# Node projection phase rebuilt as an unrolled, deeper-buffered pipeline with the bias added on VectorE, plus one more row buffer in the output phase

A Trainium2 kernel in raw Bass, reviewed for correctness before it was run.

## The reference

~~~python
import numpy as np
import jax
import jax.numpy as jnp
def _softmax(x, axis=-1):
    return jax.nn.softmax(x, axis=axis)
def _gelu(x):
    return jax.nn.gelu(x, approximate=True)
def _silu(x):
    return jax.nn.silu(x)
def _sigmoid(x):
    return jax.nn.sigmoid(x)
def _layernorm(x, axis=-1, eps=1e-05):
    m = jnp.mean(x, axis=axis, keepdims=True)
    v = jnp.var(x, axis=axis, keepdims=True)
    return (x - m) / jnp.sqrt(v + eps)
def _scatter_add(tgt, idx, src, axis=0):
    return tgt.at[idx].add(src)
def _segment_sum(src, seg, n):
    return jax.ops.segment_sum(src, seg, n)
kernel_name = 'mk_gnn_resnorm_d1_gnn_r8_62e729'
def setup_inputs(seed: int=0):
    np.random.seed(seed)
    _w = jnp.asarray
    def _rec_inputs():
        import jax
        import jax.numpy as jnp
        _gk = jax.random.key(seed)
        x = 7.22e-05 + 1 * jax.random.normal(jax.random.fold_in(_gk, 1), (6250, 256), jnp.float32)
        src = jax.random.randint(jax.random.fold_in(_gk, 2), (200000,), 0, 6250, jnp.int32)
        dst = jnp.minimum((6250 * jax.random.uniform(jax.random.fold_in(_gk, 3), (200000,)) ** 2.0).astype(jnp.int32), 49999)
        _o = jnp.argsort(dst, stable=True)
        src = src[_o]
        dst = dst[_o]
        edge_attr_5 = jax.random.uniform(jax.random.fold_in(_gk, 11), (200000, 5), jnp.float32, 0.0, 99.9996)
        node_type_19 = jax.random.randint(jax.random.fold_in(_gk, 13), (6250,), 0, 19, jnp.int32)
        return (x, src, dst, edge_attr_5, node_type_19)
    x, src, dst, edge_attr_5, node_type_19 = _rec_inputs()
    def _L0_gnn_setup():
        import jax, jax.numpy as jnp
        import numpy as np
        N = 4096
        E = 16384
        IN = 256
        OUT = 256
        TD = 32
        H = 4
        T = 19
        PROJ = OUT - 2 * TD
        DK = (OUT - TD) // H
        SQRT_DK = float(np.sqrt(DK))
        LN_EPS = 1e-05
        def time_emb(t, w, b):
            return jnp.cos(jnp.log(t + 1.0)[:, None] * w[None, :] + b[None, :])
        def typed_linear(x, W, b, node_type):
            out = jnp.zeros((x.shape[0], W.shape[2]), x.dtype)
            for t in range(W.shape[0]):
                out = jnp.where((node_type == t)[:, None], x @ W[t] + b[t], out)
            return out
        def seg_softmax(att, idx, n):
            m = jax.ops.segment_max(att, idx, num_segments=n)
            e = jnp.exp(att - m[idx])
            s = jax.ops.segment_sum(e, idx, num_segments=n)
            return e / (s[idx] + 1e-16)
        key = jax.random.key(seed)
        ks = jax.random.split(key, 8)
        x = jax.random.normal(ks[0], (N, IN), jnp.float32)
        node_type = jax.random.randint(ks[1], (N,), 0, T, jnp.int32)
        edge_index = jax.random.randint(ks[2], (2, E), 0, N, jnp.int32)
        times = jax.random.uniform(ks[3], (E, 3), jnp.float32, 0.0, 100.0)
        edge_attr = jnp.concatenate([times, node_type[edge_index[0]][:, None].astype(jnp.float32), node_type[edge_index[1]][:, None].astype(jnp.float32)], axis=1)
        s = 0.02
        Wk = jax.random.normal(ks[4], (T, IN, PROJ), jnp.float32) * s
        Wq = jax.random.normal(ks[5], (T, IN, PROJ), jnp.float32) * s
        Wv = jax.random.normal(ks[6], (T, IN, PROJ), jnp.float32) * s
        bk = jnp.zeros((T, PROJ), jnp.float32)
        bq = jnp.zeros((T, PROJ), jnp.float32)
        bv = jnp.zeros((T, PROJ), jnp.float32)
        Wa = jax.random.normal(ks[7], (T, 2 * OUT, IN), jnp.float32) * s
        ba = jnp.zeros((T, IN), jnp.float32)
        gamma = jnp.ones((T, IN), jnp.float32)
        beta = jnp.zeros((T, IN), jnp.float32)
        w_time = jnp.asarray(1.0 / 10 ** np.linspace(0, 1.5, TD), jnp.float32)
        b_time = jnp.zeros((TD,), jnp.float32)
        return dict(x=x, node_type=node_type, edge_index=edge_index, edge_attr=edge_attr, Wk=Wk, bk=bk, Wq=Wq, bq=bq, Wv=Wv, bv=bv, Wa=Wa, ba=ba, gamma=gamma, beta=beta, w_time=w_time, b_time=b_time)
    _L0_gnn_all = _L0_gnn_setup()
    _L0_gnn_in = {k: v for k, v in _L0_gnn_all.items() if k in ('Wk', 'bk', 'Wq', 'bq', 'Wv', 'bv', 'Wa', 'ba', 'gamma', 'beta', 'w_time', 'b_time')}
    del _L0_gnn_all
    return {'x': x, 'src': src, 'dst': dst, 'edge_attr_5': edge_attr_5, 'node_type_19': node_type_19, 'L0_gnn_Wk': _L0_gnn_in['Wk'], 'L0_gnn_bk': _L0_gnn_in['bk'], 'L0_gnn_Wq': _L0_gnn_in['Wq'], 'L0_gnn_bq': _L0_gnn_in['bq'], 'L0_gnn_Wv': _L0_gnn_in['Wv'], 'L0_gnn_bv': _L0_gnn_in['bv'], 'L0_gnn_Wa': _L0_gnn_in['Wa'], 'L0_gnn_ba': _L0_gnn_in['ba'], 'L0_gnn_gamma': _L0_gnn_in['gamma'], 'L0_gnn_beta': _L0_gnn_in['beta'], 'L0_gnn_w_time': _L0_gnn_in['w_time'], 'L0_gnn_b_time': _L0_gnn_in['b_time']}
def reference(x, src, dst, edge_attr_5, node_type_19, L0_gnn_Wk, L0_gnn_bk, L0_gnn_Wq, L0_gnn_bq, L0_gnn_Wv, L0_gnn_bv, L0_gnn_Wa, L0_gnn_ba, L0_gnn_gamma, L0_gnn_beta, L0_gnn_w_time, L0_gnn_b_time):
    import jax
    import jax.numpy as jnp
    def _L0_gnn_ref(x, node_type, edge_index, edge_attr, Wk, bk, Wq, bq, Wv, bv, Wa, ba, gamma, beta, w_time, b_time):
        import jax, jax.numpy as jnp
        import numpy as np
        N = 4096
        E = 16384
        IN = 256
        OUT = 256
        TD = 32
        H = 4
        T = 19
        PROJ = OUT - 2 * TD
        DK = (OUT - TD) // H
        SQRT_DK = float(np.sqrt(DK))
        LN_EPS = 1e-05
        def time_emb(t, w, b):
            return jnp.cos(jnp.log(t + 1.0)[:, None] * w[None, :] + b[None, :])
        def typed_linear(x, W, b, node_type):
            out = jnp.zeros((x.shape[0], W.shape[2]), x.dtype)
            for t in range(W.shape[0]):
                out = jnp.where((node_type == t)[:, None], x @ W[t] + b[t], out)
            return out
        def seg_softmax(att, idx, n):
            m = jax.ops.segment_max(att, idx, num_segments=n)
            e = jnp.exp(att - m[idx])
            s = jax.ops.segment_sum(e, idx, num_segments=n)
            return e / (s[idx] + 1e-16)
        row, col = (edge_index[0], edge_index[1])
        n = x.shape[0]
        K = typed_linear(x, Wk, bk, node_type)
        Q = typed_linear(x, Wq, bq, node_type)
        V = typed_linear(x, Wv, bv, node_type)
        e0 = time_emb(edge_attr[:, 0], w_time, b_time)
        e1 = time_emb(edge_attr[:, 1], w_time, b_time)
        e2 = time_emb(edge_attr[:, 2], w_time, b_time)
        def edge_msgs(Kn, Qn, Vn, ek, eq):
            k = jnp.concatenate([Kn, ek], axis=1).reshape(-1, H, DK)
            q = jnp.concatenate([Qn, eq], axis=1).reshape(-1, H, DK)
            att = jnp.einsum('ehd,ed->eh', k, q.sum(axis=1)) / SQRT_DK
            v = jnp.concatenate([Vn, ek], axis=1).reshape(-1, H, DK)
            return (att, v)
        att, v = edge_msgs(K[row], Q[col], V[row], e1, e2)
        att_i, v_i = edge_msgs(K[col], Q[row], V[col], e2, e1)
        att = seg_softmax(att, col, n)
        att_i = seg_softmax(att_i, row, n)
        res = (v * att[:, :, None]).reshape(-1, H * DK)
        res = jnp.concatenate([res, e0], axis=1)
        res_i = (v_i * att_i[:, :, None]).reshape(-1, H * DK)
        res_i = jnp.concatenate([res_i, e0], axis=1)
        agg = jax.ops.segment_sum(res, col, num_segments=n) + jax.ops.segment_sum(res_i, row, num_segments=n)
        h = jnp.concatenate([agg, agg], axis=1)
        o = typed_linear(h, Wa, ba, node_type)
        y = o + x
        mu = y.mean(axis=-1, keepdims=True)
        var = y.var(axis=-1, keepdims=True)
        yn = (y - mu) / jnp.sqrt(var + LN_EPS)
        return yn * gamma[node_type] + beta[node_type]
    edge_index = jnp.stack([src, dst])
    x = _layernorm(x + _L0_gnn_ref(x, node_type_19, edge_index, edge_attr_5, L0_gnn_Wk, L0_gnn_bk, L0_gnn_Wq, L0_gnn_bq, L0_gnn_Wv, L0_gnn_bv, L0_gnn_Wa, L0_gnn_ba, L0_gnn_gamma, L0_gnn_beta, L0_gnn_w_time, L0_gnn_b_time), axis=-1)
    return x
_drawn_inputs = setup_inputs
def setup_inputs(seed=0):
    import zlib
    import numpy as np
    out = dict(_drawn_inputs(seed))
    spreads = {'L0_gnn_bk': (0.0, 0.8),
     'L0_gnn_bq': (0.0, 0.8),
     'L0_gnn_bv': (0.0, 0.8),
     'L0_gnn_ba': (0.0, 0.8),
     'L0_gnn_gamma': (1.0, 0.2),
     'L0_gnn_beta': (0.0, 0.1),
     'L0_gnn_b_time': (0.0, 0.1)}
    factors = {'L0_gnn_Wk': 8.0, 'L0_gnn_Wq': 8.0, 'L0_gnn_Wv': 8.0}
    for name, (base, spread) in spreads.items():
        noise = np.random.default_rng([zlib.crc32(name.encode()), seed]).standard_normal(out[name].shape)
        drawn = base * np.exp(spread * noise) if base else spread * noise
        out[name] = jnp.asarray(drawn.astype(out[name].dtype))
    for name, factor in factors.items():
        out[name] = (out[name] * factor).astype(out[name].dtype)
    return out
~~~

## The kernel before

This version passed the check below.

Parts that the change does not touch are left out, as marked.

~~~python
import math
from contextlib import ExitStack
import numpy as np
import concourse.bass as bass
from concourse import mybir
F32 = mybir.dt.float32
BF16 = mybir.dt.bfloat16
F16 = mybir.dt.float16
I32 = mybir.dt.int32
ALU = mybir.AluOpType
ACT = mybir.ActivationFunctionType
AX = mybir.AxisListType.X
P = 128
MAGIC = 12582912.0
LOW = -1.0e38
PAD_LO = 128.0
LN_EPS = 1e-05
class Sizes:
    def __init__(self, x, dst, Wk, Wa, w_time):
        self.N, self.IN = x.shape
        self.E = dst.shape[0]
        self.T, _, self.PROJ = Wk.shape
# ... lines 23 to 63 left out
def chain(eng, sem, base=0):
# ... lines 65 to 69 left out
    return link, n
def bc(ap, axis, count):
    shape = list(ap.shape)
    shape.insert(axis, count)
    return ap.unsqueeze(axis).broadcast_to(shape)
class Scope:
# ... lines 76 to 78 left out
    def sb(self, name, shape, dt=F32):
        return self.ctx.enter_context(self.nc.sbuf_tensor(f"{self.tag}_{name}", shape, dt))
    def pb(self, name, shape=(P, 512), dt=F32):
        return self.ctx.enter_context(self.nc.psum_tensor(f"{self.tag}_{name}", list(shape), dt))
    def sem(self, name):
        self.held.append(self.nc.alloc_semaphore(f"{self.tag}_{name}"))
# ... lines 85 to 109 left out
            link, _ = chain(dve, s_dve)
            dve.wait_ge(s_pool, 3)
            link(nc.vector.tensor_copy(k.ident_b[:], k.ident[:]))
            link(nc.vector.tensor_copy(k.ramp[:], ramp_i[:]))
            link(nc.vector.tensor_copy(k.ramp16[:], bc(k.ramp[:], 2, 16)))
def projection_weights(nc, k, S, w, Wk, bk, Wq, bq, Wv, bv):
    KO = S.KW + S.DK
    for c in range(S.KC):
        r = slice(c * P, (c + 1) * P)
        nc.scalar.dma_start(w.Wqr[:, c, :, :], Wq[:, r, :].rearrange("t p n -> p t n")).then_inc(w.s_w, 16)
        nc.scalar.dma_start(w.W[:, c, :, 0:S.PROJ], Wv[:, r, :].rearrange("t p n -> p t n")).then_inc(w.s_w, 16)
        nc.scalar.dma_start(w.W[:, c, :, KO:S.TW], Wk[:, r, :].rearrange("t p n -> p t n")).then_inc(w.s_w, 16)
    nc.scalar.dma_start(w.bias[:, :, 0:S.PROJ], bv.unsqueeze(0)).then_inc(w.s_w, 16)
    nc.scalar.dma_start(w.bias[:, :, KO:S.TW], bk.unsqueeze(0)).then_inc(w.s_w, 16)
    nc.scalar.dma_start(w.bqr[:], bq.unsqueeze(0)).then_inc(w.s_w, 16)
def group_nodes(nc, k, S, ntype, slots, w, *params):
    T, NO, CN, NTT, N = S.T, S.NO, S.CN, S.NTT, S.N
    RN = N - CN * P
    per = 512 // NO
    parts = [(t, min(t + per, T)) for t in range(0, T, per)]
    with ExitStack() as ctx:
        s = Scope(nc, ctx, "group")
        ty = s.sb("ty", [P, NO], I32)
        ids = s.sb("ids", [P, NO], I32)
        none = s.sb("none", [P, NTT], I32)
        one = s.sb("one", [P, T, NO])
        col = s.sb("col", [P, T, NO])
# ... lines 137 to 151 left out
        NIN = 16 * ((CN > 0) + (RN > 0))
        @block.sync
        def _(sp):
# ... lines 155 to 157 left out
            if RN:
                sp.dma_start(ty[0:RN, CN:CN + 1], ntype[CN * P:N].unsqueeze(1)).then_inc(s_in, 16)
            sp.wait_ge(s_none, 1)
            sp.dma_start(slots.rearrange("(p c) o -> p (c o)", p=P), none[:]).then_inc(s_n, 16)
            sp.wait_ge(s_scat, 16 * NO)
            sp.dma_start(k.nodes[:], slots.rearrange("(p c) o -> p (c o)", p=P)).then_inc(s_out, 16)
            sp.wait_ge(s_out, 16)
        @block.scalar
# ... lines 166 to 168 left out
        def _(pool):
# ... lines 170 to 177 left out
            for c in range(NO):
                nc.gpsimd.indirect_dma_start(slots, bass.IndirectOffsetOnAxis(addr[:, c:c + 1], 0), ids[:, c:c + 1], None,
                                             bounds_check=last_slot, oob_is_err=False).then_inc(s_scat, 16)
            pool.wait_ge(s_scat, 16 * NO)
        @block.tensor
# ... lines 183 to 191 left out
        def _(dve):
# ... lines 193 to 197 left out
            link(nc.vector.tensor_scalar(inval[:], ty[:], float(T), float(1 << 20), ALU.is_ge, ALU.mult))
            nc.vector.tensor_tensor(one[:], bc(ty[:], 1, T), bc(k.ramp[:, 0:T], 2, NO), ALU.is_equal).then_inc(s_one, 1)
            dve.wait_ge(s_sum, 1)
            for n, (a, b) in enumerate(parts):
# ... lines 202 to 230 left out
            link(nc.vector.tensor_scalar(k.ttype[:], tt[:], -1.0, None, ALU.add))
def tile_types(nc, k, S, eng, n):
    _, types = nc.values_load_multi_w_load_instructions(
        k.ttype[0:1, bass.ds(n * S.B, S.B)], engines=[eng.engine], min_val=0, max_val=S.T - 1,
        skip_runtime_bounds_check_because="a tile's type")
    return types
def in_turns(eng, count, body):
    if count > 2:
        with eng.Fori(0, count // 2 - 1) as i:
            body(2 * i, 0, i, True)
            body(2 * i + 1, 1, i, True)
    body(count - 2, 0, count // 2 - 1, True)
    body(count - 1, 1, count // 2 - 1, False)
def project(nc, k, S, x, w, table, joint):
    H, DK, PROJ, T, KC, B, NBT, N, IN = S.H, S.DK, S.PROJ, S.T, S.KC, S.B, S.NBT, S.N, S.IN
    TAIL = PROJ - (H - 1) * DK
    WN, QO = S.TW, S.KW
    KO = QO + DK
    with ExitStack() as ctx:
        s = Scope(nc, ctx, "proj")
        W, Wqr, bias, bqr, s_w = w.W, w.Wqr, w.bias, w.bqr, w.s_w
        idx = [s.sb(f"idx{h}", [P, B], I32) for h in range(2)]
        xr = [s.sb(f"xr{h}", [P, B, IN]) for h in range(2)]
        xT = s.sb("xT", [P, B, IN])
        kv = [s.sb(f"kv{h}", [P, B, WN]) for h in range(2)]
        pT = [s.pb(f"pT{n}", [P, 2, IN]) for n in range(2)]
        pP = [s.pb(f"pP{n}") for n in range(B)]
        s_wq, s_clr, s_idx, s_xT, s_xTc, s_p, s_kv, s_turn, s_dve, s_x = [
            s.sem(n) for n in ("wq", "clr", "idx", "xT", "xTc", "p", "kv", "turn", "dve", "x")]
        s_g = [s.sem(f"g{h}") for h in range(2)]
        s_sc = [s.sem(f"sc{h}") for h in range(2)]
        block = ctx.enter_context(nc.Block())
        @block.sync
        def _(sp):
            sp.dma_start(joint[:, S.OUT:], x).then_inc(s_x, 16)
            for h in range(2):
                sp.wait_ge(s_sc[h], 16 * B * (NBT // 2))
            sp.wait_ge(s_x, 16)
        @block.gpsimd
        def _(pool):
            last_node = nc.gpsimd.to_reg(N - 1)
            def gather_x(n, h):
                pool.wait_ge(s_idx, n + 1)
                pool.sem_inc(s_turn, 1)
                for j in range(B):
                    nc.gpsimd.indirect_dma_start(xr[h][:, j, :], None, x, bass.IndirectOffsetOnAxis(idx[h][:, j:j + 1], 0),
                                                 bounds_check=last_node, oob_is_err=False).then_inc(s_g[h], 16)
            def body(n, h, turn, more):
                if more:
                    gather_x(n + 1, 1 - h)
                pool.wait_ge(s_kv, n + 1)
                pool.sem_inc(s_turn, 1)
                for j in range(B):
                    nc.gpsimd.indirect_dma_start(table, bass.IndirectOffsetOnAxis(idx[h][:, j:j + 1], 0), kv[h][:, j, :], None,
                                                 bounds_check=last_node, oob_is_err=False).then_inc(s_sc[h], 16)
            nc.gpsimd.memset(xr[1][:], 0.0)
            nc.gpsimd.memset(xr[0][:], 0.0).then_inc(s_clr, 1)
            pool.wait_ge(s_clr, 1)
            gather_x(0, 0)
            in_turns(pool, NBT, body)
        @block.vector
        def _(dve):
            link, _ = chain(dve, s_dve)
            dve.wait_ge(s_w, 16 * (3 * KC + 3))
            for to, of in ((W, Wqr), (bias, bqr)):
                lead = [slice(None)] * (len(of.shape) - 1)
                def q(a, b):
                    return of[tuple(lead + [slice(a, b)])]
                def o(a, b):
                    return to[tuple(lead + [slice(QO + a, QO + b)])]
                link(nc.vector.tensor_tensor(o(0, DK), q(0, DK), q(DK, 2 * DK), ALU.add))
                link(nc.vector.tensor_tensor(o(0, DK), o(0, DK), q(2 * DK, 3 * DK), ALU.add))
                link(nc.vector.tensor_tensor(o(0, TAIL), o(0, TAIL), q(3 * DK, PROJ), ALU.add))
            nc.vector.memset(bias[:, :, PROJ:QO], 0.0)
            nc.vector.memset(W[:, :, :, PROJ:QO], 0.0).then_inc(s_wq, 1)
        @block.tensor
        def _(pe):
            pe.wait_ge(s_wq, 1)
            def body(n, h, turn, more):
                types = tile_types(nc, k, S, nc.tensor, n)
                pe.wait_ge(s_g[h], 16 * B * (turn + 1))
                pe.wait_ge(s_xTc, 2 * n)
                for j in range(B):
                    for c in range(KC):
                        last = nc.tensor.transpose(pT[j // 2][:, j % 2, c * P:(c + 1) * P], xr[h][:, j, c * P:(c + 1) * P], k.ident[:])
                    if j % 2:
                        last.then_inc(s_xT, 1)
                pe.wait_ge(s_kv, n)
                for j in range(B):
                    if j % 2 == 0:
                        pe.wait_ge(s_xTc, 2 * n + j // 2 + 1)
                    for c in range(KC):
                        nc.tensor.matmul(pP[j][:, 0:WN], xT[:, j, c * P:(c + 1) * P],
                                         W[:].rearrange("p c t n -> p c (t n)")[:, c, bass.ds(types[j] * WN, WN)],
                                         start=(c == 0), stop=False)
                    nc.tensor.matmul(pP[j][:, 0:WN], k.ones[0:1, :], bias[:].rearrange("p t n -> p (t n)")[:, bass.ds(types[j] * WN, WN)],
                                     start=False, stop=True).then_inc(s_p, 1)
            in_turns(pe, NBT, body)
        @block.scalar
        def _(act):
            def stage(n, h, turn):
                act.wait_ge(s_sc[h], 16 * B * turn)
                nc.scalar.activation(idx[h][:], k.nodes[:, bass.ds(n * B, B)], ACT.Copy).then_inc(s_idx, 1)
            def body(n, h, turn, more):
                if more:
                    stage(n + 1, 1 - h, turn + h)
                for j in range(2):
                    act.wait_ge(s_xT, 2 * n + j + 1)
                    act.wait_ge(s_p, n * B)
                    nc.scalar.activation(xT[:, 2 * j:2 * j + 2, :], pT[j][:], ACT.Copy).then_inc(s_xTc, 1)
                act.wait_ge(s_sc[h], 16 * B * turn)
                for j in range(B):
                    act.wait_ge(s_p, n * B + j + 1)
                    last = nc.scalar.activation(kv[h][:, j, :], pP[j][:, 0:WN], ACT.Copy)
                last.then_inc(s_kv, 1)
            stage(0, 0, 0)
            in_turns(act, NBT, body)
def one_hots(nc, S, k, oh_lo, oh_hi, piece, ramp_hi, par, col):
    for d in range(2):
        nc.vector.tensor_tensor(oh_lo[:, par, d], bc(piece[:, d, 0, bass.ds(col, S.SG)], 1, P), k.ramp16[:], ALU.is_equal)
        last = nc.vector.tensor_tensor(oh_hi[:, par, d], bc(piece[:, d, 1, bass.ds(col, S.SG)], 1, S.NO), ramp_hi[:], ALU.is_equal)
    return last
def sort_edges(nc, k, S, src, dst, edge_attr, recs, otile1, bys):
    CT, SG, NO = S.CT, S.SG, S.NO
    with ExitStack() as ctx:
        s = Scope(nc, ctx, "sort")
        k.padslot = s.sb("padslot", [P, S.NPC], I32)
        own = s.sb("own", [P, 2, CT])
        piece = s.sb("piece", [P, 2, 2, CT], BF16)
# ... lines 360 to 370 left out
def count_owners(nc, k, S, src, dst, edge_attr, recs, otile1, own, piece, inval, ln, ramp_hi, oh_lo, oh_hi, tri, sel, block4, base):
    CT, CE, REST, SG, NO, NT, NPC = S.CT, S.CE, S.REST, S.SG, S.NO, S.NT, S.NPC
    NG = CT // SG
    LN = S.LN
    TC = -(-NT // 4)
    assert TC <= 512
    with ExitStack() as ctx:
# ... lines 378 to 404 left out
        def _(sp):
            sp.wait_ge(s_c, 1)
            for d, a in enumerate((dst, src)):
                sp.dma_start(raw[:, d, 0:CE], a[0:CE * P].rearrange("(p c) -> p c", p=P)).then_inc(s_in, 16)
                if REST:
                    sp.dma_start(raw[0:REST, d, CE:CE + 1], a[CE * P:].unsqueeze(1)).then_inc(s_in, 16)
            sp.wait_ge(s_c, 2)
            sp.dma_start(ea[:, 0:CE, :], edge_attr[0:CE * P, :].rearrange("(p c) f -> p c f", p=P)).then_inc(s_ea, 16)
# ... lines 413 to 510 left out
        def _(pe):
            pe.wait_ge(s_c, 3)
            nc.tensor.matmul(pH[0][:, 0:LN * NO], zero[:, 0:P], zero[:], start=True, stop=True)
            nc.tensor.matmul(pH[1][:, 0:LN * NO], zero[:, 0:P], zero[:], start=True, stop=True).then_inc(s_h, 1)
            with pe.Fori(0, NG // 2) as i:
                for par in range(2):
# ... lines 517 to 522 left out
            for d in range(2):
                pe.wait_ge(s_hc, d + 1)
                nc.tensor.matmul(pO[0][:, 0:NO], k.below[:], tot[:, d, :], start=True, stop=True)
                nc.tensor.matmul(pO[1][:, 0:NO], k.ones[:], tot[:, d, :], start=True, stop=True).then_inc(s_o, 1)
                pe.wait_ge(s_oc, d + 1)
                for n in range(4):
# ... lines 529 to 531 left out
def place_edges(nc, k, S, recs, bys, own, piece, inval, ln, ramp_hi, oh_lo, oh_hi, tri, sel, block4, base):
    CT, SG, NO, NT, REC, LN = S.CT, S.SG, S.NO, S.NT, S.REC, S.LN
    NG = CT // SG
    U = 4
    LO = LN * NO
    assert S.NPC > NG
    with ExitStack() as ctx:
# ... lines 539 to 568 left out
        def _(act):
            def stage(g, par):
                nc.scalar.activation(own_g[:, par], own[:, :, bass.ds(g * SG, SG)], ACT.Copy)
                nc.scalar.activation(piece_g[:, par, 0:4 * SG].rearrange("p (d a t) -> p d a t", d=2, a=2), piece[:, :, :, bass.ds(g * SG, SG)], ACT.Copy).then_inc(s_stage, 1)
            def transposed(n, u):
                act.wait_ge(s_tps, n + 1)
                nc.scalar.activation(t_lo[:, u % 2], pT[:], ACT.Copy).then_inc(s_tlo, 1)
            def counters(d, n):
                act.wait_ge(s_cnt[d], n + 1)
                nc.scalar.activation(whole[:, d, :], pC[d][:, 0:LO], ACT.Copy, scale=1.0 / 512, bias=MAGIC).then_inc(s_whole, 1)
                act.wait_ge(s_whole, 2 * n + d + 1)
                nc.scalar.activation(cur[:, d, 0, :], whole[:, d, :], ACT.Copy, scale=128.0, bias=-128.0 * MAGIC).then_inc(s_cur[d], 1)
            act.wait_ge(s_addr, 1)
            stage(0, 0)
            transposed(0, 0)
            for d in range(2):
                counters(d, 0)
            def body(g, par, i, more):
                if more:
                    act.wait_ge(s_addr, g + 1)
# ... lines 589 to 593 left out
                nc.scalar.activation(rec[:, par, :, S.LO], piece[:, 0, 0, bass.ds(g * SG, SG)], ACT.Copy)
                nc.scalar.activation(rec[:, par, :, S.SRC], own[:, 1, bass.ds(g * SG, SG)], ACT.Copy).then_inc(s_rec, 1)
                for u in range(U):
                    if u < U - 1:
# ... lines 598 to 603 left out
        def _(pe):
# ... lines 605 to 614 left out
            def spread(g, par, u):
                pe.wait_ge(s_rows, g + 1)
                for b in range(2):
                    pe.wait_ge(s_eq[b], U * g + u)
                    nc.tensor.matmul(pB[b][:], sel[:, u % 2 * 4 + u // 2 * 2 + b, :], rows[:, par],
                                     start=True, stop=True).then_inc(s_b[b], 1)
            def look_up(g, par, u):
                d, n = u % 2, U * g + u
# ... lines 623 to 635 left out
            for d in range(2):
                nc.tensor.matmul(pC[d][:, 0:LO], k.ident[:], base[:, d].rearrange("p l o -> p (l o)"), start=True, stop=True).then_inc(s_cnt[d], 1)
            owner_rows(0, 0)
            transposes(0, 0, 0)
            spread(0, 0, 0)
            def body(g, par, i, more):
                for u in range(U):
                    if u < U - 1:
# ... lines 644 to 655 left out
        def _(dve):
# ... lines 657 to 662 left out
            PER = 5
            def owner_rows(g, par):
                dve.wait_ge(s_rowp, g + 1)
                nc.vector.tensor_tensor(rows[:, par], bc(pR[0:64, 0, :], 1, 4), block4[:], ALU.mult).then_inc(s_rows, 1)
            def low_parts(d, n):
                dve.wait_ge(s_cur[d], n + 1)
# ... lines 669 to 672 left out
            for d in range(2):
                low_parts(d, 0)
            def body(g, par, i, more):
                link, n_link = chain(dve, s_link, g * PER)
                for u in range(U):
# ... lines 678 to 732 left out
def angle_table(nc, k, S, s, w_time, b_time, blk):
    G, TD, REC = S.G, S.TD, S.REC
# ... lines 735 to 761 left out
def exchange(nc, k, S, w_time, b_time, table, recs, spill, mid, runs, bys):
    NT, G, DK, PROJ, TD, H, NO, N, RC, REC = S.NT, S.G, S.DK, S.PROJ, S.TD, S.H, S.NO, S.N, S.RC, S.REC
    NS = NT // G
    GW = 2 * PROJ + DK
    KE = PROJ + TD
    VK = 2 * PROJ
    QT = DK - TD
    F3 = 3 * TD
    HG = G // 2
    XT = HG * F3
    RW = TD + S.TW + TD
    RQ = TD + S.KW
    R = 3
    PER = 12
    TAIL = NS - NS // PER * PER
    NOW = S.NOW
    assert TAIL >= 4
    with ExitStack() as ctx:
# ... lines 780 to 809 left out
        NTAB = 16 * 3 * (1 + (NO > 1))
# ... lines 811 to 1047 left out
def softmax(nc, k, S, d, att_d, keys, alpha_d, mid=None, bys=None):
    TP, SPn, H, NT2 = S.TP, S.SP, S.H, S.NT2
    C = TP * P
    SCALE = 1.0 / math.sqrt(S.DK)
    with ExitStack() as ctx:
# ... lines 1053 to 1075 left out
        NIN = 1 + 2 * (SPn > 1)
        @block.sync
        def _(sp):
# ... lines 1079 to 1081 left out
            if SPn > 1:
                with nc.allow_non_contiguous_dma(reason="one word of each partition"):
                    sp.dma_start(key[1:SPn, 0:1], kv[0:SPn * C].rearrange("(p c) -> p c", p=SPn)[0:SPn - 1, C - 1:C]).then_inc(s_in, 16)
                    sp.dma_start(key[0:SPn - 1, C + 1:C + 2], kv[0:SPn * C].rearrange("(p c) -> p c", p=SPn)[1:SPn, 0:1]).then_inc(s_in, 16)
            for h in range(H):
                sp.dma_start(a[:, h, :].rearrange("p (t e) -> p t e", e=P),
                             att_d[0:SPn * TP, h, :].rearrange("(p t) e -> p t e", p=SPn)).then_inc(s_a, 16)
            for h in range(H):
                sp.wait_ge(s_exp, h + 1)
                sp.dma_start(alpha_d[0:SPn * TP, h, :].rearrange("(p t) e -> p t e", p=SPn),
                             a[:, h, :].rearrange("p (t e) -> p t e", e=P)).then_inc(s_x, 16)
            nz = 0
            while nz * P < w * H:
                rest = alpha_d[SPn * TP:NT2, :, :].rearrange("t h e -> (t h) e")
                r = min(P, w * H - nz * P)
                sp.dma_start(rest[nz * P:nz * P + r, :], zero[0:r, :]).then_inc(s_x, 16)
                nz += 1
            sp.wait_ge(s_x, 16 * (H + nz))
        @block.tensor
        def _(pe):
            for f in range(2):
                pe.wait_ge(s_c, f + 1)
                nc.tensor.transpose(pE[0:H, f * P:f * P + SPn], ends[:, f, :], k.ident[0:SPn, 0:SPn]).then_inc(s_t, 1)
            for n in range(2):
                pe.wait_ge(s_c, 3 + n)
                nc.tensor.transpose(pE[0:H, 0:SPn], ends[:, 2, :], k.ident[0:SPn, 0:SPn]).then_inc(s_t, 1)
                pe.wait_ge(s_e, n + 1)
                src = carry[:, 0:SPn] if n % 2 == 0 else carry[:, 2:SPn + 2]
                nc.tensor.transpose(pF[0:SPn, 0:H], src, k.ident[0:H, 0:H]).then_inc(s_f, 1)
        @block.gpsimd
        def _(pool):
            if bys is not None:
                last_slot = nc.gpsimd.to_reg(P * S.NT - 1)
                for n in range(S.AHEAD):
                    pool.wait_ge(s_pb[n % 8], 16 * (n // 8 + 1))
                    pool.sem_inc(s_turn, 1)
                    for t in range(S.LATER):
                        forward(nc, S, pb[n % 8], t, bys, last_slot).then_inc(s_sc[n % 8], 16)
                for n in range(8):
                    pool.wait_ge(s_sc[n], 16 * S.LATER * (S.AHEAD // 8))
        @block.scalar
        def _(act):
            if bys is not None:
                for n in range(S.AHEAD):
                    if n >= 8:
                        act.wait_ge(s_sc[n % 8], 16 * S.LATER * (n // 8))
                    nc.scalar.dma_start(pb[n % 8][:], mid[:, n * S.G + S.NOW:(n + 1) * S.G, :]).then_inc(s_pb[n % 8], 16)
            for h in range(H):
# ... lines 1130 to 1172 left out
def to_runs(nc, k, S, s, d, crd, keys, att_d, load=None):
    NT, H, NB = S.NT, S.H, S.NB
    NK = -(-NB * 32 // P)
# ... lines 1176 to 1232 left out
    def _(act):
# ... lines 1234 to 1238 left out
        for n, bs in enumerate(loads):
            act.wait_ge(s_t, n + 1)
            nc.scalar.activation(attT[:, bs[0]:bs[0] + len(bs), :], pA[n % 2][:, 0:len(bs), :], ACT.Copy).then_inc(s_c, 1)
def weights(nc, k, S, d, alpha_d, al, tiles=None, of=None):
    NB, H = S.NB, S.H
    with ExitStack() as ctx2:
# ... lines 1245 to 1266 left out
        def _(act):
            for n, bs in enumerate(loads):
                act.wait_ge(s_t, n + 1)
                nc.scalar.activation(al[:, bs[0] * 32:(bs[-1] + 1) * 32, :].rearrange("p t h -> p (t h)"),
                                     pA[n % 2][:, 0:len(bs), :].rearrange("p b e -> p (b e)"), ACT.Copy).then_inc(s_c, 1)
def aggregate(nc, k, S, s2, d, rows_v, head, al, total, crd=None, mid=None, bys=None):
    NT, G, DK, H, VW, NO = S.NT, S.G, S.DK, S.H, S.VW, S.NO
    NS = NT // G
    AW = VW + H
    HG = G // 2
# ... lines 1277 to 1285 left out
    ONLY = S.LEAD if bys is not None else 0
    SKIP = S.AHEAD if bys is not None else 0
    BOTH = NS - ONLY - SKIP if bys is not None else 0
# ... lines 1289 to 1305 left out
    def _(pool):
        if bys is not None:
            last_slot = nc.gpsimd.to_reg(P * S.NT - 1)
            with pool.Fori(0, (NS - SKIP) // 4) as i:
                for j in range(4):
                    pool.wait_ge(s_pb[j], 16 * (i + 1))
                    pool.sem_inc(s_turn, 1)
                    for t in range(S.LATER):
                        forward(nc, S, pb[j], t, bys, last_slot).then_inc(s_sc[j], 16)
    @block.sync
    def _(sp):
        def passed(n, j, i):
            sp.wait_ge(s_sc[j], 16 * S.LATER * i)
            sp.dma_start(pb[j][:], mid[:, bass.ds(n * G + S.NOW, S.LATER), :]).then_inc(s_pb[j], 16)
        if bys is not None:
# ... lines 1321 to 1327 left out
        def step(n, j, i, left):
            if left >= 4:
                sp.wait_ge(s_p, (n + 2) * HG)
                load(n + 4, j)
            if left >= 5:
# ... lines 1333 to 1335 left out
    def _(pe):
        def step(n, j, i, left):
            h = j % 2
            pe.wait_ge(s_oh, n + 1)
            pe.wait_ge(s_w, n + 1)
            pe.wait_ge(s_al, n + 1)
            for t in range(G):
# ... lines 1343 to 1346 left out
                if t % 2:
                    last.then_inc(s_p, 1)
        rounds(pe, step)
    @block.scalar
    def _(act):
        def scores_back():
            if bys is not None:
                v = bys.rearrange("(p c) f -> p c f", p=P)
                for j in range(4):
                    act.wait_ge(s_sc[j], 16 * S.LATER * ((NS - SKIP) // 4))
                for a in range(0, NT, NT // 8):
                    nc.scalar.dma_start(crd[:, a:a + NT // 8, :], v[:, a:a + NT // 8, S.SC:S.SC + H + 1]).then_inc(s_x, 16)
        def step(n, j, i, left):
            h = j % 2
            nc.scalar.activation(neg[h][:], k.lo[:, bass.ds(n * G, G)], ACT.Copy, scale=-1.0).then_inc(s_neg, 1)
            nc.scalar.activation(row[j][:, :, VW:AW], al[:, bass.ds(n * G, G), :], ACT.Copy).then_inc(s_al, 1)
            act.wait_ge(s_neg, n + 1)
            for t in range(G):
                last = nc.scalar.activation(off[:, t, :], k.ramp[:], ACT.Abs, bias=neg[h][:, t:t + 1])
            last.then_inc(s_off, 1)
            act.wait_ge(s_off, n + 1)
            act.wait_ge(s_p, n * HG)
            nc.scalar.activation(oh[h][:], off[:], ACT.Relu, bias=1.0, scale=-1.0).then_inc(s_oh, 1)
        rounds(act, step, scores_back)
        if bys is not None:
            act.wait_ge(s_x, 16 * 8)
    @block.vector
    def _(dve):
        nc.vector.memset(den[:], 0.0).then_inc(s_p, HG)
        nc.vector.memset(total[:], 0.0).then_inc(s_add, 2 * HG)
        def weigh(n, j, i):
            dve.wait_ge(s_v[j], 16 * (i + 1))
            r = row[j][:, :, head:head + H * DK].rearrange("p t (h f) -> p t h f", h=H)
            nc.vector.tensor_tensor(r, r, bc(al[:, bass.ds(n * G, G), :], 3, DK), ALU.mult).then_inc(s_w, 1)
        def add(n, j):
            _, tiles = nc.values_load_multi_w_load_instructions(
                k.otile[d][0:1, bass.ds(n * G, G)], engines=[nc.vector.engine], min_val=0, max_val=NO - 1,
                skip_runtime_bounds_check_because="an owner's tile")
            for q in range(HG):
                dve.wait_ge(s_p, (n + 1) * HG + q + 1)
                dve.wait_ge(s_add, n * HG + 2 * HG + q)
                o = total[:, bass.ds(tiles[2 * q] * AW, AW)]
# ... lines 1389 to 1409 left out
def store_sums(nc, k, S, total, joint, W, Wa):
    OUT, NO, N, OC = S.OUT, S.NO, S.N, S.OC
    AW = S.VW + S.H
    t = total[:].rearrange("p (o f) -> p o f", f=AW)
    with ExitStack() as ctx:
# ... lines 1415 to 1425 left out
        @block.scalar
        def _(act):
            for c in range(OC):
                nc.scalar.dma_start(W[:, c], Wa[:, c * P:(c + 1) * P, :].rearrange("t p n -> p t n")).then_inc(s_w, 16)
                nc.scalar.dma_start(W2[:, c], Wa[:, OUT + c * P:OUT + (c + 1) * P, :].rearrange("t p n -> p t n")).then_inc(s_w, 16)
        @block.vector
        def _(dve):
            dve.wait_ge(s_w, 32 * OC)
            nc.vector.tensor_tensor(W, W, W2[:], ALU.add).then_inc(s_wr, 1)
            dve.wait_ge(s_wr, 1)
def output(nc, k, S, W, joint, ba, gamma, beta, out):
    T, OUT, IN, B, NBT, N, OC = S.T, S.OUT, S.IN, S.B, S.NBT, S.N, S.OC
    RB = 3
    with ExitStack() as ctx:
        s = Scope(nc, ctx, "out")
        par = s.sb("par", [P, T, 2 * IN])
        bias = s.sb("bias", [1, T, IN])
        row = [s.sb(f"row{n}", [P, B, OUT + IN]) for n in range(RB)]
        aT = [s.sb(f"aT{n}", [P, B, OUT]) for n in range(2)]
        y = s.sb("y", [P, B, IN])
        u = s.sb("u", [P, B, IN])
        v = s.sb("v", [P, B, IN])
        z = [s.sb(f"z{n}", [P, B, IN]) for n in range(2)]
        sq = s.sb("sq", [P, 2, B, IN])
        total = s.sb("total", [P, 2, B])
# ... lines 1451 to 1463 left out
        def _(sp):
            sp.dma_start(bias[:], ba.unsqueeze(0)).then_inc(s_b, 16)
            for j, of in enumerate((gamma, beta)):
                sp.dma_start(par[:, :, j * IN:(j + 1) * IN], bc(of, 0, P)).then_inc(s_par, 16)
            for h in range(2):
                sp.wait_ge(s_sc[h], 16 * B * ((NBT + 1 - h) // 2))
        @block.gpsimd
        def _(pool):
            last_node = nc.gpsimd.to_reg(N - 1)
            def gathers(n):
                if n >= RB:
                    pool.wait_ge(s_z, n - RB + 1)
                    pool.sem_inc(s_turn, 1)
                for j in range(B):
                    nc.gpsimd.indirect_dma_start(row[n % RB][:, j, :], None, joint,
                                                 bass.IndirectOffsetOnAxis(k.nodes[:, n * B + j:n * B + j + 1], 0),
                                                 bounds_check=last_node, oob_is_err=False).then_inc(s_g[n % RB], 16)
            for r in row:
                nc.gpsimd.memset(r[:], 0.0).then_inc(s_clr, 1)
            pool.wait_ge(s_clr, RB)
            pool.sem_inc(s_turn, 1)
            gathers(0)
            gathers(1)
            for n in range(NBT):
                if n + 2 < NBT:
                    gathers(n + 2)
                pool.wait_ge(s_z, n + 1)
                pool.sem_inc(s_turn, 1)
                for j in range(B):
                    nc.gpsimd.indirect_dma_start(out, bass.IndirectOffsetOnAxis(k.nodes[:, n * B + j:n * B + j + 1], 0), z[n % 2][:, j, :], None,
                                                 bounds_check=last_node, oob_is_err=False).then_inc(s_sc[n % 2], 16)
        @block.tensor
        def _(pe):
            flat = bias[:].rearrange("p t n -> p (t n)")
            def transposes(n):
                h = n % 2
                pe.wait_ge(s_g[n % RB], 16 * B * (n // RB + 1))
                if n >= 2:
                    pe.wait_ge(s_aTc, 2 * (n - 1))
# ... lines 1503 to 1509 left out
            for n in range(NBT):
# ... lines 1511 to 1516 left out
                for j in range(B):
# ... lines 1518 to 1523 left out
                    nc.tensor.matmul(pP[h][j // 2][:, j % 2, :], k.ones[0:1, :], flat[:, bass.ds(types[j] * IN, IN)],
                                     start=False, stop=True).then_inc(s_p, 1)
        @block.scalar
        def _(act):
            def turned(n):
                for j in range(2):
                    act.wait_ge(s_aT, 2 * n + j + 1)
                    if n >= 2:
                        act.wait_ge(s_p, (n - 1) * B)
                    nc.scalar.activation(aT[n % 2][:, 2 * j:2 * j + 2, :], pT[n % 2][j][:], ACT.Copy).then_inc(s_aTc, 1)
            turned(0)
            for m in range(NBT + 1):
# ... lines 1536 to 1552 left out
        def _(dve):
# ... lines 1554 to 1557 left out
            for m in range(NBT + 1):
                n = m - 1
                if n >= 0:
                    nc.vector.tensor_scalar(mean[:, 1, :], total[:, 1, :], -1.0 / IN, None, ALU.mult).then_inc(s_m2, 1)
                if m < NBT:
                    types = tile_types(nc, k, S, nc.vector, m)
                    x = row[m % RB][:, :, OUT:OUT + IN]
                    for j in range(B):
                        dve.wait_ge(s_p, m * B + j // 2 * 2 + 2)
                        last = nc.vector.scalar_tensor_tensor(out=y[:, j, :], in0=x[:, j, :], scalar=1.0, in1=pP[m % 2][j // 2][:, j % 2, :],
                                                              op0=ALU.mult, op1=ALU.add, accum_out=total[:, 0, j:j + 1])
                    last.then_inc(s_y, 1)
                    dve.wait_ge(s_y, m + 1)
                    nc.vector.tensor_scalar(mean[:, 0, :], total[:, 0, :], -1.0 / IN, None, ALU.mult).then_inc(s_m1, 1)
                    if m == 0:
                        dve.wait_ge(s_par, 32)
# ... lines 1574 to 1581 left out
                if n >= 0:
                    dve.wait_ge(s_q2, n + 1)
                nc.vector.tensor_scalar(var[:], dev[:], 1.0 / IN, LN_EPS, ALU.mult, ALU.add).then_inc(s_var, 1)
                dve.wait_ge(s_root, m + 1)
                link(nc.vector.reciprocal(inv[:], root[:]))
                if n >= 0:
                    if n >= 2:
                        dve.wait_ge(s_sc[n % 2], 16 * B * (n // 2))
                    for j in range(B):
                        last = nc.vector.tensor_scalar(z[n % 2][:, j, :], v[:, j, :], mean[:, 1, j:j + 1], inv[:, 1, j:j + 1], ALU.add, ALU.mult)
# ... lines 1592 to 1600 left out
def gnn_resnorm(nc, x, src, dst, edge_attr_5, node_type_19, Wk, bk, Wq, bq, Wv, bv, Wa, ba, gamma, beta, w_time, b_time, out):
    Scope.held = []
    S = Sizes(x, dst, Wk, Wa, w_time)
    slots = nc.dram_tensor("slots", [P * S.NTT, 1], I32, kind="Internal").ap()
    joint = nc.dram_tensor("joint", [S.N, S.OUT + S.IN], F32, kind="Internal").ap()
    table = nc.dram_tensor("table", [S.N, S.TW], F32, kind="Internal").ap()
    recs = nc.dram_tensor("recs", [P * S.NT, S.REC], F32, kind="Internal").ap()
    spill = nc.dram_tensor("spill", [P, S.NT, S.VW], F32, kind="Internal").ap()
    mid = nc.dram_tensor("mid", [P, S.NT, S.RC], F32, kind="Internal").ap()
    bys = nc.dram_tensor("bys", [P * S.NT, S.RC], F32, kind="Internal").ap()
    runs = nc.dram_tensor("runs", [P, S.NT, S.H + 1], F32, kind="Internal").ap()
    otile1 = nc.dram_tensor("otile1", [1, S.NT], I32, kind="Internal").ap()
    keys = [nc.dram_tensor(f"keys{d}", [S.NT2, P], F32, kind="Internal").ap() for d in range(2)]
    att = [nc.dram_tensor(f"att{d}", [S.NT2, S.H, P], F32, kind="Internal").ap() for d in range(2)]
    alpha = [nc.dram_tensor(f"alpha{d}", [S.NT2, S.H, P], F32, kind="Internal").ap() for d in range(2)]
    with ExitStack() as ctx:
# ... lines 1617 to 1620 left out
        k.ramp = s.sb("ramp", [P, P])
        k.ones = s.sb("ones", [P, P])
        k.below = s.sb("below", [P, P])
        k.nodes = s.sb("nodes", [P, S.NTT], I32)
        k.ttype = s.sb("ttype", [1, S.NTT], I32)
        k.ramp16 = s.sb("ramp16", [P, P, S.SG], BF16)
        constants(nc, k, S)
        with ExitStack() as ctx1:
            s1 = Scope(nc, ctx1, "weights")
            w = Kept()
            w.W = s1.sb("W", [P, S.KC, S.T, S.TW])
            w.Wqr = s1.sb("Wqr", [P, S.KC, S.T, S.PROJ])
            w.bias = s1.sb("bias", [1, S.T, S.TW])
            w.bqr = s1.sb("bqr", [1, S.T, S.PROJ])
            w.s_w = s1.sem("w")
            group_nodes(nc, k, S, node_type_19, slots, w, Wk, bk, Wq, bq, Wv, bv)
            project(nc, k, S, x, w, table, joint)
        Scope.retire(nc)
        with ExitStack() as ctx2:
            s2 = Scope(nc, ctx2, "edge")
            k.otile = [s2.sb("otile0", [1, S.NT], I32)]
            sort_edges(nc, k, S, src, dst, edge_attr_5, recs, otile1, bys)
            Scope.retire(nc)
            exchange(nc, k, S, w_time, b_time, table, recs, spill, mid, runs, bys)
            Scope.retire(nc)
            AW = S.VW + S.H
# ... lines 1647 to 1667 left out
            with ExitStack() as ctx3:
# ... lines 1669 to 1676 left out
                W = k.acc0[:, 0:S.OC * S.T * S.IN].rearrange("p (c t n) -> p c t n", c=S.OC, t=S.T)
# ... lines 1678 to 1681 left out
_INS = ["x", "src", "dst", "edge_attr_5", "node_type_19", "L0_gnn_Wk", "L0_gnn_bk", "L0_gnn_Wq", "L0_gnn_bq", "L0_gnn_Wv",
        "L0_gnn_bv", "L0_gnn_Wa", "L0_gnn_ba", "L0_gnn_gamma", "L0_gnn_beta", "L0_gnn_w_time", "L0_gnn_b_time"]
def kernel(**inputs):
# ... lines 1685 to 1688 left out
    for name in _INS:
        a = np.ascontiguousarray(inputs[name])
        arrays[f"in_{name}"] = a
        args.append(nc.dram_tensor(f"in_{name}", a.shape, mybir.dt.from_np(a.dtype), kind="ExternalInput").ap())
    out = nc.dram_tensor("out_x", inputs["x"].shape, F32, kind="ExternalOutput").ap()
# ... lines 1694 to 1697 left out
~~~

## The change

The projection phase drops its two-slot dynamic loop and is unrolled over the node tiles. Four gather buffers, two transposed buffers and three result buffers let gathers, transposes, matmuls and scatters of several tiles overlap. The bias is replicated to all 128 partitions by broadcast DMAs, so VectorE adds it while evacuating PSUM. This removes one matmul per `j` of each tile and leaves ScalarE with only the transposed copies. The output phase's gather ring grows from three buffers to four, with its prefetch distance following `RB`.

~~~diff
--- before.py
+++ after.py
@@ -118,11 +118,11 @@
         r = slice(c * P, (c + 1) * P)
         nc.scalar.dma_start(w.Wqr[:, c, :, :], Wq[:, r, :].rearrange("t p n -> p t n")).then_inc(w.s_w, 16)
         nc.scalar.dma_start(w.W[:, c, :, 0:S.PROJ], Wv[:, r, :].rearrange("t p n -> p t n")).then_inc(w.s_w, 16)
         nc.scalar.dma_start(w.W[:, c, :, KO:S.TW], Wk[:, r, :].rearrange("t p n -> p t n")).then_inc(w.s_w, 16)
-    nc.scalar.dma_start(w.bias[:, :, 0:S.PROJ], bv.unsqueeze(0)).then_inc(w.s_w, 16)
-    nc.scalar.dma_start(w.bias[:, :, KO:S.TW], bk.unsqueeze(0)).then_inc(w.s_w, 16)
-    nc.scalar.dma_start(w.bqr[:], bq.unsqueeze(0)).then_inc(w.s_w, 16)
+    nc.scalar.dma_start(w.bias[:, :, 0:S.PROJ], bc(bv, 0, P)).then_inc(w.s_w, 16)
+    nc.scalar.dma_start(w.bias[:, :, KO:S.TW], bc(bk, 0, P)).then_inc(w.s_w, 16)
+    nc.scalar.dma_start(w.bqr[:], bc(bq, 0, P)).then_inc(w.s_w, 16)
 def group_nodes(nc, k, S, ntype, slots, w, *params):
     T, NO, CN, NTT, N = S.T, S.NO, S.CN, S.NTT, S.N
     RN = N - CN * P
     per = 512 // NO
@@ -244,51 +244,90 @@
 def project(nc, k, S, x, w, table, joint):
     H, DK, PROJ, T, KC, B, NBT, N, IN = S.H, S.DK, S.PROJ, S.T, S.KC, S.B, S.NBT, S.N, S.IN
     TAIL = PROJ - (H - 1) * DK
     WN, QO = S.TW, S.KW
-    KO = QO + DK
+    RB = 4
+    RK = 3
     with ExitStack() as ctx:
         s = Scope(nc, ctx, "proj")
         W, Wqr, bias, bqr, s_w = w.W, w.Wqr, w.bias, w.bqr, w.s_w
-        idx = [s.sb(f"idx{h}", [P, B], I32) for h in range(2)]
-        xr = [s.sb(f"xr{h}", [P, B, IN]) for h in range(2)]
-        xT = s.sb("xT", [P, B, IN])
-        kv = [s.sb(f"kv{h}", [P, B, WN]) for h in range(2)]
-        pT = [s.pb(f"pT{n}", [P, 2, IN]) for n in range(2)]
+        xr = [s.sb(f"xr{h}", [P, B, IN]) for h in range(RB)]
+        xT = [s.sb(f"xT{h}", [P, B, IN]) for h in range(2)]
+        kv = [s.sb(f"kv{h}", [P, B, WN]) for h in range(RK)]
+        pT = [[s.pb(f"pT{h}{n}", [P, 2, IN]) for n in range(2)] for h in range(2)]
         pP = [s.pb(f"pP{n}") for n in range(B)]
-        s_wq, s_clr, s_idx, s_xT, s_xTc, s_p, s_kv, s_turn, s_dve, s_x = [
-            s.sem(n) for n in ("wq", "clr", "idx", "xT", "xTc", "p", "kv", "turn", "dve", "x")]
-        s_g = [s.sem(f"g{h}") for h in range(2)]
-        s_sc = [s.sem(f"sc{h}") for h in range(2)]
+        s_wq, s_clr, s_xT, s_xTc, s_p, s_kv, s_turn, s_dve, s_x = [
+            s.sem(n) for n in ("wq", "clr", "xT", "xTc", "p", "kv", "turn", "dve", "x")]
+        s_g = [s.sem(f"g{h}") for h in range(RB)]
+        s_sc = [s.sem(f"sc{h}") for h in range(RK)]
         block = ctx.enter_context(nc.Block())
         @block.sync
         def _(sp):
             sp.dma_start(joint[:, S.OUT:], x).then_inc(s_x, 16)
-            for h in range(2):
-                sp.wait_ge(s_sc[h], 16 * B * (NBT // 2))
+            for h in range(RK):
+                sp.wait_ge(s_sc[h], 16 * B * ((NBT + RK - 1 - h) // RK))
             sp.wait_ge(s_x, 16)
         @block.gpsimd
         def _(pool):
             last_node = nc.gpsimd.to_reg(N - 1)
-            def gather_x(n, h):
-                pool.wait_ge(s_idx, n + 1)
-                pool.sem_inc(s_turn, 1)
+            def gathers(n):
+                if n >= RB:
+                    pool.wait_ge(s_xT, 2 * (n - RB + 1))
+                    pool.sem_inc(s_turn, 1)
                 for j in range(B):
-                    nc.gpsimd.indirect_dma_start(xr[h][:, j, :], None, x, bass.IndirectOffsetOnAxis(idx[h][:, j:j + 1], 0),
-                                                 bounds_check=last_node, oob_is_err=False).then_inc(s_g[h], 16)
-            def body(n, h, turn, more):
-                if more:
-                    gather_x(n + 1, 1 - h)
-                pool.wait_ge(s_kv, n + 1)
-                pool.sem_inc(s_turn, 1)
+                    nc.gpsimd.indirect_dma_start(xr[n % RB][:, j, :], None, x,
+                                                 bass.IndirectOffsetOnAxis(k.nodes[:, n * B + j:n * B + j + 1], 0),
+                                                 bounds_check=last_node, oob_is_err=False).then_inc(s_g[n % RB], 16)
+            for h in range(RB):
+                nc.gpsimd.memset(xr[h][:], 0.0).then_inc(s_clr, 1)
+            pool.wait_ge(s_clr, RB)
+            pool.sem_inc(s_turn, 1)
+            for n in range(RB - 1):
+                gathers(n)
+            for n in range(NBT):
+                if n + RB - 1 < NBT:
+                    gathers(n + RB - 1)
                 for j in range(B):
-                    nc.gpsimd.indirect_dma_start(table, bass.IndirectOffsetOnAxis(idx[h][:, j:j + 1], 0), kv[h][:, j, :], None,
-                                                 bounds_check=last_node, oob_is_err=False).then_inc(s_sc[h], 16)
-            nc.gpsimd.memset(xr[1][:], 0.0)
-            nc.gpsimd.memset(xr[0][:], 0.0).then_inc(s_clr, 1)
-            pool.wait_ge(s_clr, 1)
-            gather_x(0, 0)
-            in_turns(pool, NBT, body)
+                    pool.wait_ge(s_kv, n * B + j + 1)
+                    pool.sem_inc(s_turn, 1)
+                    nc.gpsimd.indirect_dma_start(table, bass.IndirectOffsetOnAxis(k.nodes[:, n * B + j:n * B + j + 1], 0), kv[n % RK][:, j, :], None,
+                                                 bounds_check=last_node, oob_is_err=False).then_inc(s_sc[n % RK], 16)
+        @block.tensor
+        def _(pe):
+            def transposes(n):
+                h = n % 2
+                pe.wait_ge(s_g[n % RB], 16 * B * (n // RB + 1))
+                if n >= 2:
+                    pe.wait_ge(s_xTc, 2 * (n - 1))
+                for j in range(B):
+                    for c in range(KC):
+                        last = nc.tensor.transpose(pT[h][j // 2][:, j % 2, c * P:(c + 1) * P], xr[n % RB][:, j, c * P:(c + 1) * P], k.ident[:])
+                    if j % 2:
+                        last.then_inc(s_xT, 1)
+            transposes(0)
+            pe.wait_ge(s_wq, 1)
+            for n in range(NBT):
+                if n + 1 < NBT:
+                    transposes(n + 1)
+                types = tile_types(nc, k, S, nc.tensor, n)
+                for j in range(B):
+                    if j % 2 == 0:
+                        pe.wait_ge(s_xTc, 2 * n + j // 2 + 1)
+                    if n:
+                        pe.wait_ge(s_kv, (n - 1) * B + j + 1)
+                    for c in range(KC):
+                        last = nc.tensor.matmul(pP[j][:, 0:WN], xT[n % 2][:, j, c * P:(c + 1) * P],
+                                                W[:].rearrange("p c t n -> p c (t n)")[:, c, bass.ds(types[j] * WN, WN)],
+                                                start=(c == 0), stop=(c == KC - 1))
+                    last.then_inc(s_p, 1)
+        @block.scalar
+        def _(act):
+            for n in range(NBT):
+                for j in range(2):
+                    act.wait_ge(s_xT, 2 * n + j + 1)
+                    if n >= 2:
+                        act.wait_ge(s_p, (n - 1) * B)
+                    nc.scalar.activation(xT[n % 2][:, 2 * j:2 * j + 2, :], pT[n % 2][j][:], ACT.Copy).then_inc(s_xTc, 1)
         @block.vector
         def _(dve):
             link, _ = chain(dve, s_dve)
             dve.wait_ge(s_w, 16 * (3 * KC + 3))
@@ -300,52 +339,19 @@
                     return to[tuple(lead + [slice(QO + a, QO + b)])]
                 link(nc.vector.tensor_tensor(o(0, DK), q(0, DK), q(DK, 2 * DK), ALU.add))
                 link(nc.vector.tensor_tensor(o(0, DK), o(0, DK), q(2 * DK, 3 * DK), ALU.add))
                 link(nc.vector.tensor_tensor(o(0, TAIL), o(0, TAIL), q(3 * DK, PROJ), ALU.add))
-            nc.vector.memset(bias[:, :, PROJ:QO], 0.0)
-            nc.vector.memset(W[:, :, :, PROJ:QO], 0.0).then_inc(s_wq, 1)
-        @block.tensor
-        def _(pe):
-            pe.wait_ge(s_wq, 1)
-            def body(n, h, turn, more):
-                types = tile_types(nc, k, S, nc.tensor, n)
-                pe.wait_ge(s_g[h], 16 * B * (turn + 1))
-                pe.wait_ge(s_xTc, 2 * n)
+                if to is W:
+                    nc.vector.memset(W[:, :, :, PROJ:QO], 0.0).then_inc(s_wq, 1)
+            link(nc.vector.memset(bias[:, :, PROJ:QO], 0.0))
+            flat = bias[:].rearrange("p t n -> p (t n)")
+            for n in range(NBT):
+                types = tile_types(nc, k, S, nc.vector, n)
+                if n >= RK:
+                    dve.wait_ge(s_sc[n % RK], 16 * B * (n // RK))
                 for j in range(B):
-                    for c in range(KC):
-                        last = nc.tensor.transpose(pT[j // 2][:, j % 2, c * P:(c + 1) * P], xr[h][:, j, c * P:(c + 1) * P], k.ident[:])
-                    if j % 2:
-                        last.then_inc(s_xT, 1)
-                pe.wait_ge(s_kv, n)
-                for j in range(B):
-                    if j % 2 == 0:
-                        pe.wait_ge(s_xTc, 2 * n + j // 2 + 1)
-                    for c in range(KC):
-                        nc.tensor.matmul(pP[j][:, 0:WN], xT[:, j, c * P:(c + 1) * P],
-                                         W[:].rearrange("p c t n -> p c (t n)")[:, c, bass.ds(types[j] * WN, WN)],
-                                         start=(c == 0), stop=False)
-                    nc.tensor.matmul(pP[j][:, 0:WN], k.ones[0:1, :], bias[:].rearrange("p t n -> p (t n)")[:, bass.ds(types[j] * WN, WN)],
-                                     start=False, stop=True).then_inc(s_p, 1)
-            in_turns(pe, NBT, body)
-        @block.scalar
-        def _(act):
-            def stage(n, h, turn):
-                act.wait_ge(s_sc[h], 16 * B * turn)
-                nc.scalar.activation(idx[h][:], k.nodes[:, bass.ds(n * B, B)], ACT.Copy).then_inc(s_idx, 1)
-            def body(n, h, turn, more):
-                if more:
-                    stage(n + 1, 1 - h, turn + h)
-                for j in range(2):
-                    act.wait_ge(s_xT, 2 * n + j + 1)
-                    act.wait_ge(s_p, n * B)
-                    nc.scalar.activation(xT[:, 2 * j:2 * j + 2, :], pT[j][:], ACT.Copy).then_inc(s_xTc, 1)
-                act.wait_ge(s_sc[h], 16 * B * turn)
-                for j in range(B):
-                    act.wait_ge(s_p, n * B + j + 1)
-                    last = nc.scalar.activation(kv[h][:, j, :], pP[j][:, 0:WN], ACT.Copy)
-                last.then_inc(s_kv, 1)
-            stage(0, 0, 0)
-            in_turns(act, NBT, body)
+                    dve.wait_ge(s_p, n * B + j + 1)
+                    nc.vector.tensor_tensor(kv[n % RK][:, j, :], pP[j][:, 0:WN], flat[:, bass.ds(types[j] * WN, WN)], ALU.add).then_inc(s_kv, 1)
 def one_hots(nc, S, k, oh_lo, oh_hi, piece, ramp_hi, par, col):
     for d in range(2):
         nc.vector.tensor_tensor(oh_lo[:, par, d], bc(piece[:, d, 0, bass.ds(col, S.SG)], 1, P), k.ramp16[:], ALU.is_equal)
         last = nc.vector.tensor_tensor(oh_hi[:, par, d], bc(piece[:, d, 1, bass.ds(col, S.SG)], 1, S.NO), ramp_hi[:], ALU.is_equal)
@@ -1434,9 +1440,9 @@
             nc.vector.tensor_tensor(W, W, W2[:], ALU.add).then_inc(s_wr, 1)
             dve.wait_ge(s_wr, 1)
 def output(nc, k, S, W, joint, ba, gamma, beta, out):
     T, OUT, IN, B, NBT, N, OC = S.T, S.OUT, S.IN, S.B, S.NBT, S.N, S.OC
-    RB = 3
+    RB = 4
     with ExitStack() as ctx:
         s = Scope(nc, ctx, "out")
         par = s.sb("par", [P, T, 2 * IN])
         bias = s.sb("bias", [1, T, IN])
@@ -1481,13 +1487,13 @@
             for r in row:
                 nc.gpsimd.memset(r[:], 0.0).then_inc(s_clr, 1)
             pool.wait_ge(s_clr, RB)
             pool.sem_inc(s_turn, 1)
-            gathers(0)
-            gathers(1)
+            for n in range(RB - 1):
+                gathers(n)
             for n in range(NBT):
-                if n + 2 < NBT:
-                    gathers(n + 2)
+                if n + RB - 1 < NBT:
+                    gathers(n + RB - 1)
                 pool.wait_ge(s_z, n + 1)
                 pool.sem_inc(s_turn, 1)
                 for j in range(B):
                     nc.gpsimd.indirect_dma_start(out, bass.IndirectOffsetOnAxis(k.nodes[:, n * B + j:n * B + j + 1], 0), z[n % 2][:, j, :], None,
@@ -1629,10 +1635,10 @@
             s1 = Scope(nc, ctx1, "weights")
             w = Kept()
             w.W = s1.sb("W", [P, S.KC, S.T, S.TW])
             w.Wqr = s1.sb("Wqr", [P, S.KC, S.T, S.PROJ])
-            w.bias = s1.sb("bias", [1, S.T, S.TW])
-            w.bqr = s1.sb("bqr", [1, S.T, S.PROJ])
+            w.bias = s1.sb("bias", [P, S.T, S.TW])
+            w.bqr = s1.sb("bqr", [P, S.T, S.PROJ])
             w.s_w = s1.sem("w")
             group_nodes(nc, k, S, node_type_19, slots, w, Wk, bk, Wq, bq, Wv, bv)
             project(nc, k, S, x, w, table, joint)
         Scope.retire(nc)
~~~

## The check

The check is the build for the chip, then a run in the instruction-level simulator with its race detector on. The run must end, and the outputs must be finite and agree with the reference within bounds. The ways it can end:

A. it passes
B. a data race: two accesses to the same memory (SBUF, PSUM or DRAM) that nothing orders, a PSUM bank conflict among them
C. a semaphore race: a wait that different increments can meet, or an increment or clear that is not ordered with a wait and can change what the wait sees
D. deadlock or hang: instructions wait on each other for ever, whether the build finds the cycle, the simulator stops, or the run times out
E. NaN or inf turns up in an output or on the way
F. wrong values: finite, but they differ from the reference by more than the check allows
G. a read of memory that was never written or still holds another tile's data, or an access out of bounds
H. the build refuses the kernel: no space, an operand or instruction that the hardware rules do not allow, or a check of the builder such as low-precision accumulation
I. the chip stops the program with an error

## The review, before the run

Sizes used: N=6250, IN=256, T=19, PROJ=192, DK=56. KW=224 and TW=472 are inferred from the slices. B=4 and KC=2. NBT is about 18, and the final counts below also hold for odd NBT.

**xr (4 slots).**
- Pool clears all four and waits with `pool.wait_ge(s_clr, RB)` before any gather.
- PE reads after `s_g[n % RB] >= 16 * B * (n // RB + 1)`.
- Reuse waits on `s_xT >= 2 * (n - RB + 1)`, which means the transposes of tile n-4 are done. No later increment of the same `s_g` can meet an earlier wait.

**pT (2×2 banks).** PE refills after `s_xTc >= 2 * (n - 1)`, so both ScalarE copies of tile n-2 are done. ScalarE reads after `2 * n + j + 1`, and PE is on another bank by then.

**xT (2 slots).** ScalarE overwrites after `s_p >= (n - 1) * B`, so the matmuls through tile n-2 are finished. PE reads after `2 * n + j // 2 + 1`.

**pP (4 banks).** Each is one bank, since 472 ≤ 512. VectorE reads after `n * B + j + 1`. PE rewrites after `s_kv >= (n - 1) * B + j + 1`, and `s_kv` now counts once per j in all three users. The group is closed by `stop=(c == KC - 1)`.

PSUM totals 4+4 = 8 banks, exactly full. The output phase appears to use the same eight.

**kv (3 slots).** VectorE waits `s_sc[n % RK] >= 16 * B * (n // RK)`, exactly the scatters already issued on that slot. Tile n's scatters cannot contribute early. The sync engine's final count `(NBT + RK - 1 - h) // RK` gives 6,6,6 for 18 tiles and 6,6,5 for 17.

**Weights and bias.**
- The nine weight DMAs still match `16 * (3 * KC + 3)`.
- `s_wq` fires on the memset of W's gap, after the linked W sums, so PE sees a complete W.
- PE no longer reads the bias. VectorE reads it only after linked sums and a linked memset.
- `bc(bv, 0, P)` has the same form as the gamma/beta load.
- All 472 columns on 128 partitions are written.

**Deadlock.** PE order is T0, T1, M0, T2, M1 and so on. T(n+1) needs ScalarE copies through n-1, and those need only M(n-3). Pool iteration n issues gather n+3, which needs T(n-1), then scatters n. VectorE tile n needs scatter n-3, issued earlier. Every dependency points backwards, so no cycle.

**Indices.** `k.nodes` and `k.ttype` are settled in the previous block. Static columns of `k.nodes` as offsets, and `tile_types` on VectorE, already appear in `output`. Skipped padding rows hold zeros or old finite data, and their scatters are skipped too.

**Numerics.** An fp32 add replaces the one-row bias matmul. One PSUM and one SBUF input are legal.

**SBUF, projection.**
- W 71,744, Wqr 29,184, bias 35,872 and bqr 14,592 come to 151,392 bytes per partition. A one-partition tensor already reserved those bytes everywhere, so widening the bias is free.
- xr 16,384, xT 8,192 and kv 22,656 add 47,232.
- Constants add about 7,000, for a total near 205,600.
- The Trainium skill's SBUF page gives about 208 KiB usable, or 212,992 bytes. It fits with roughly 7 KB spare.

**Output.** The extra row costs 8,192 bytes. The named large tiles come to about 128,000 bytes, plus `k.acc0` near 51,000 and constants. Even with three NT-long words per partition kept alive, that is about 206,000. What else is held lies in omitted lines, so this place deserves the least trust. Reuse stays correct: `s_z >= n - RB + 1` follows both the PE and VectorE reads of tile n-4. The visible uses all index by `RB`; the allocation of `s_g` is hidden and presumably does too.

Chances: A 88%, B 2%, C 2%, D 1%, E 0.5%, F 1%, G 1%, H 4%, I 0.5%.

Forecast: A

## The result

The version passed the check. It also gave the right result on a Trainium2 chip.

## Which parts matter

Each of these was run through the same check:

- the change without its part at lines 122 to 124 (from `nc.scalar.dma_start(w.bias[:, :, 0:S.PROJ], bv.unsqueeze(0)).then_inc(`) of the kernel before: was refused by the build ("AssertionError: in_.size() = 3648, out.size() = 466944 in_.shape = (1, 19, 192), out.shape = (128, 19, 192) /   line 1642, in gnn_resnorm: group_nodes(nc, k, S, node_type_19, slots, w, Wk, bk, Wq, bq, Wv, bv) /   line 165, in group_nodes: @block.scalar")

## Why

The run ended and the outputs agreed with the reference, so the waits and counts below held together. The only part left out in a run is the broadcast loads. The other slips named here were not run.

**Bias on all partitions.** VectorE adds a [P, WN] slice of `flat`, so each partition needs its own copy. `w.bias` and `w.bqr` were widened to P, and the loads became `bc(bv, 0, P)` and its two siblings. These belong together: with the old loads the build stopped at `in_.shape = (1, 19, 192), out.shape = (128, 19, 192)`. That run shows the refusal of mismatched sizes and nothing about the rest of the pipeline.

**`s_kv` changed its unit.** It once counted a tile and now counts one `j`, because each `tensor_tensor` ends with `.then_inc(s_kv, 1)`. Both waiters were rescaled. PE uses `pe.wait_ge(s_kv, (n - 1) * B + j + 1)` before rewriting `pP[j]`, and Pool uses `pool.wait_ge(s_kv, n * B + j + 1)` before scattering. Had PE kept `pe.wait_ge(s_kv, n)`, at n = 2 it would ask for two increments out of the eight due from tiles 0 and 1. It could then overwrite a bank VectorE was still reading.

**Ring reuse.**
- `xr`: Pool waits `s_xT` for `2 * (n - RB + 1)`, so tile n-4 is transposed before its slot is filled again. PE saw that slot's `s_g` in full before transposing, so the next gather's increments cannot help the earlier wait.
- `pT`: `pe.wait_ge(s_xTc, 2 * (n - 1))` covers both copies of tile n-2, the last user of that pair of banks.
- `xT`: `act.wait_ge(s_p, (n - 1) * B)` covers the matmuls of tile n-2.
- `kv`: `dve.wait_ge(s_sc[n % RK], 16 * B * (n // RK))` is the full count of scatters already due on that slot. Scatter n follows VectorE's writes of tile n, so it cannot raise the count early.

**Last scatters.** `16 * B * ((NBT + RK - 1 - h) // RK)` is the exact number per slot. With 18 tiles each slot takes six rounds. Keeping `NBT // 2` would ask for nine, a wait never met.

**W and bias.** `s_wq` fires on the memset of W's gap, after linked sums of W, so PE sees a finished W although the bias sums come later. The bias memset is itself linked before VectorE reads `flat`. Without that link the read would rest on program order alone; the body of `chain` is left out above.

**Order of progress.** PE transposes n+1 before the matmuls of n. Those transposes need ScalarE through tile n-1, which needs matmuls only through n-3. Gather n+3 needs the transposes of n-1. All dependencies point to earlier work.

**Space.** `pT` and `pP` take eight PSUM banks. The bias tiles already cost their bytes on all partitions, so the new SBUF cost in the projection is the extra `xr`, `xT` and `kv` slots, 19,840 bytes per partition with the inferred `TW` of 472, before the dropped `idx`. The build accepted this and the fourth output row.

The evidence does not give the margin left in SBUF, nor whether the deeper rings made the kernel faster.

## On a chip

A simulator pass does not fix how the engines and DMA queues interleave on silicon, and the Trainium skill's "PSUM — Partial Sum Buffer" says two engines on one bank and quadrant at the same time raise an error there rather than stall. Here the version also gave the right result on a Trainium2 chip; repeated runs on the chip are not shown, so ordering beyond that result rests on the waits in the code.

## The review in hindsight

The forecast was right. The deciding step was counting each rescaled semaphore against its users, above all "`s_kv` now counts once per j in all three users" and the per-slot totals for `s_sc`, followed by the argument that "Every dependency points backwards".

The largest doubt, 4% on H, came from the SBUF sum for the output phase, where allocations are left out. The build settled that it fits but not how closely, so the 7 KB figure for the projection remains an estimate. It rests partly on inferred sizes such as `TW`; the refused build's shapes confirm T = 19 and PROJ = 192.

The review compared the new loads with the gamma and beta load and noted that all 128 partitions are written. The run with the old loads bears out that the wider tiles need them. No step in the review is contradicted by the runs.

## What to carry to other kernels

When a tile is widened from one partition to 128, change every load into it as well: here the build refused a load whose source kept one row. When a semaphore's unit changes from per tile to per piece, rescale every wait on it and every final drain count, and recount with the real number of trips. For each deepened ring, name every reader of the slot, on each engine and in each DMA, and check that the refill waits until all of them have finished.
